# A change to a kernel

A Trainium2 kernel in raw Bass. Each change is traced through the code before it is run; then its result is given, and at the end why.

## The inputs

The reference program's inputs, by name, type and shape:

~~~text
x: float32 [4, 256, 128]
ctx_1024: float32 [4, 64, 128]
mask_BxSxS2_ik0: int32 [4, 256, 64]
mask_SxS2_fk0: float32 [256, 64]
L0_xattn_W_kv: float32 [128, 256]
L0_xattn_b_kv: float32 [256]
L0_xattn_W_q: float32 [128, 128]
L0_xattn_b_q: float32 [128]
L0_xattn_W_o: float32 [128, 128]
L0_xattn_b_o: float32 [128]
L0_ffn_centroids: float32 [16, 128]
L0_ffn_expert_biases: float32 [16]
L0_ffn_Wr: float32 [16, 128, 128]
L0_ffn_br: float32 [16, 128]
L0_ffn_Ws: float32 [2, 128, 128]
L0_ffn_bs: float32 [2, 128]
L1_xattn_ln_gamma: float32 [128]
L1_xattn_ln_beta: float32 [128]
L1_xattn_w_q: float32 [128, 1024]
L1_xattn_w_kv: float32 [128, 2048]
L1_xattn_w_out: float32 [1024, 128]
L1_xattn_b_out: float32 [128]
L1_xattn_gate: float32 [1]
L1_ffn_gate_w: float32 [128, 32]
L1_ffn_shared_gate_w: float32 [128, 256]
L1_ffn_shared_up_w: float32 [128, 256]
L1_ffn_shared_down_w: float32 [256, 128]
L1_ffn_routed_gate_w: float32 [32, 128, 256]
L1_ffn_routed_up_w: float32 [32, 128, 256]
L1_ffn_routed_down_w: float32 [32, 256, 128]
L2_xattn_wq: float32 [128, 128]
L2_xattn_bq: float32 [128]
L2_xattn_wk: float32 [128, 128]
L2_xattn_bk: float32 [128]
L2_xattn_wv: float32 [128, 128]
L2_xattn_bv: float32 [128]
L2_xattn_wo: float32 [128, 128]
L2_xattn_bo: float32 [128]
L2_ffn_g1: float32 [128]
L2_ffn_g2: float32 [128]
L2_ffn_Wq: float32 [128, 128]
L2_ffn_Wkc: float32 [32, 128]
L2_ffn_Wvc: float32 [32, 128]
L2_ffn_Wo: float32 [128, 128]
L2_ffn_Wr: float32 [8, 128]
L2_ffn_expert_bias: float32 [8]
L2_ffn_sW1: float32 [128, 128]
L2_ffn_sW2: float32 [128, 128]
L2_ffn_sW3: float32 [128, 128]
L2_ffn_eW1: float32 [8, 128, 128]
L2_ffn_eW2: float32 [8, 128, 128]
L2_ffn_eW3: float32 [8, 128, 128]
L3_xattn_Wq: float32 [128, 128]
L3_xattn_Wkv: float32 [256, 128]
L3_xattn_Wout: float32 [128, 128]
L3_ffn_centroids: float32 [8, 128]
L3_ffn_ln_g: float32 [8, 128]
L3_ffn_ln_b: float32 [8, 128]
L3_ffn_w1: float32 [8, 128, 512]
L3_ffn_b1: float32 [8, 512]
L3_ffn_w2: float32 [8, 512, 128]
L3_ffn_b2: float32 [8, 128]
~~~

## The kernel

This version passes the check below. Parts that the changes do not touch are left out, as marked.

~~~python
from contextlib import ExitStack
import numpy as np
import concourse.bass as bass
from concourse import mybir
F32 = mybir.dt.float32
BF16 = mybir.dt.bfloat16
I32 = mybir.dt.int32
U32 = mybir.dt.uint32
ALU = mybir.AluOpType
ACT = mybir.ActivationFunctionType
X = mybir.AxisListType.X
P = 128
B, S, D = 4, 256, 128
SC = 64
TILES = B * S // P
# ... lines 16 to 19 left out
LN = (1.0, E5)
LN_LN = (1.0 + E5, E5 * E5)
LN_RMS = (1.0 + E6, E6 * E5)
CONSTS = [("ident", 128), ("count_ge", 128), ("ones", 128), ("headmask2", 2),
# ... lines 24 to 40 left out
WINDOWS = 32 * WINDOW + B * S
# ... lines 42 to 48 left out
        self.handle, self.done = handle, 0
class Program:
    def __init__(self, nc, ctx, dram):
# ... lines 52 to 60 left out
        for name, group in GROUPS:
            if name == "l0f":
                t = self.wmoe[:, EARLY:EARLY + words(group)]
            elif name in ("l2a", "l2f", "l3a"):
# ... lines 65 to 90 left out
        self.ps = ctx.enter_context(nc.psum_tensor("ps", [P, 8, BANK], F32))
# ... lines 92 to 100 left out
def keep_busy(k, pe, times, bank=7, col=0):
# ... lines 102 to 113 left out
def norm_turn(k, outs, turned_src=0, scale=None, bias=None, beside=None, fold=None, keys=None):
    stats, aggr, var, rstd, normed, turned, centred = (k.sig(n) for n in (
        "ln_stats", "ln_aggr", "ln_var", "ln_rstd", "normed", "turned", "centred"))
    low, high = k.sig("xn_low_kept"), k.sig("xn_high_kept")
    st = k.small[:, 0:48].rearrange("p (t s) -> p t s", s=6)
    mv = k.small[:, 48:64].rearrange("p (t s) -> p t s", s=2)
    n = len(outs)
    ve = k.small[:, 64:64 + 8 * n].rearrange("p (o t) -> p o t", o=n)
    rs = k.small[:, 96:96 + 8 * n].rearrange("p (o t) -> p o t", o=n)
# ... lines 123 to 126 left out
    src = k.tiles(outs[turned_src][0])
    with k.nc.Block() as block:
        @block.vector
        def _(dve):
            if keys:
                keys.vector(dve)
            for g in range(2):
# ... lines 134 to 136 left out
                for t in four:
                    dve.wait_ge(stats.handle, stats.done + t + 1)
                    dve.bn_aggr(mv[:, t, :], st[:, t, :]).then_inc(aggr.handle, 1)
                dve.wait_ge(aggr.handle, aggr.done + 4 * g + 4)
                for o in range(n):
                    dve.tensor_scalar(ve[:, o, 4 * g:4 * g + 4], mv[:, 4 * g:4 * g + 4, 1], outs[o][1][0],
                                      outs[o][1][1], ALU.mult, ALU.add).then_inc(var.handle, 1)
            if other is not None:
                dve.tensor_scalar(nm, mv[:, :, 0], -1.0, None, ALU.mult).then_inc(var.handle, 1)
            for t in range(TILES):
                if t % 4 == 0:
                    dve.wait_ge(rstd.handle, rstd.done + t // 4 + 1)
                dve.tensor_scalar(src[:, t, :], x3[:, t, :], mv[:, t, 0:1], rs[:, turned_src, t:t + 1],
                                  ALU.subtract, ALU.mult).then_inc(normed.handle, 1)
# ... lines 151 to 153 left out
            if bias is not None:
                dve.tensor_scalar(k.xnT[:, 512:1024], k.ps[:, 1, :], scale, bias, ALU.mult,
                                  ALU.add).then_inc(high.handle, 1)
            elif scale is not None:
# ... lines 158 to 165 left out
        def _(pool):
            if keys:
                keys.pool(pool)
            for g in range(2):
                pool.wait_ge(var.handle, var.done + n * (g + 1))
                half = k.c["neghalf"][:, None, 0:4].to_broadcast([P, n, 4])
                pool.tensor_tensor(rs[:, :, 4 * g:4 * g + 4], ve[:, :, 4 * g:4 * g + 4], half,
                                   ALU.pow).then_inc(rstd.handle, 1)
            if keys:
                keys.pool_end(pool)
            if fold:
                fold.gate_row(pool)
                fold.attend.pool(pool, normed.handle, normed.done + TILES, fold.gated)
# ... lines 179 to 181 left out
        def _(pe):
            if fold:
                fold.make_keys(pe)
            elif keys:
# ... lines 186 to 188 left out
            for t in range(TILES):
                pe.wait_ge(normed.handle, normed.done + t + 1)
# ... lines 191 to 199 left out
        def _(act):
# ... lines 201 to 205 left out
            if other is not None:
                dst = k.tiles(outs[other][0])
                act.wait_ge(var.handle, var.done + 2 * n + 1)
                for t in range(TILES):
                    act.activation(dst[:, t, :], x3[:, t, :], ACT.Identity, bias=nm[:, t:t + 1]).then_inc(centred.handle, 1)
                act.wait_ge(rstd.handle, rstd.done + 2)
                for t in range(TILES):
                    act.wait_ge(centred.handle, centred.done + t + 1)
                    act.activation(dst[:, t, :], dst[:, t, :], ACT.Copy, scale=rs[:, other, t:t + 1])
            act.wait_ge(turned.handle, turned.done + 4)
            if scale is None:
                act.activation(k.xnT[:, 0:512], k.ps[:, 0, :], ACT.Copy).then_inc(low.handle, 1)
            else:
                act.activation(k.xnT[:, 0:512], k.ps[:, 0, :], ACT.Identity, scale=scale,
                               bias=bias if bias is not None else 0.0).then_inc(low.handle, 1)
# ... lines 221 to 225 left out
    if other is not None:
        var.done += 1
        centred.done += TILES
    rstd.done += 2
    normed.done += TILES
# ... lines 231 to 233 left out
def add_row(k, pool, dst, row):
    d3 = k.tiles(dst)
    return pool.tensor_tensor(d3, d3, row[:, None, :].to_broadcast([P, TILES, D]), ALU.add)
class Heads:
    def __init__(self, k, operands, at):
# ... lines 239 to 247 left out
        self.inv = take(512).rearrange("p (r n) -> p r n", r=2)
    def rows(self, t, g):
        return t[g // 2 * 64:g // 2 * 64 + 64, g % 2]
    def prob(self, b, g, i):
        return self.probs[:, b % 2, 4 * (g % 2) + 2 * (g // 2) + i, :]
class Narrow(Heads):
# ... lines 254 to 261 left out
    def ones(self, i):
        return self.densel[:, i, :]
class Shared(Heads):
    def __init__(self, k, operands, at):
        super().__init__(k, operands, at)
        self.v = self.take(256).rearrange("p (t d) -> p t d", d=32)
        self.row = k.c["ones"][:, 0:32]
# ... lines 269 to 271 left out
    def ones(self, i):
        return self.row
class NarrowKeys:
# ... lines 275 to 280 left out
    def wait(self, eng, sig):
        eng.wait_ge(sig.handle, self.base[sig] + 1)
# ... lines 283 to 290 left out
    def keep(self, act):
        self.wait(act, self.made)
        act.activation(self.a.kT, self.k.ps[:, 2, 0:256], ACT.Identity,
                       bias=self.bk if self.bk is not None else 0.0).then_inc(self.kept.handle, 1)
# ... lines 295 to 297 left out
    def scalar(self, act):
        self.keep(act)
        self.wait(act, self.kept)
        for x in range(2):
            if x not in self.by_vector:
                for m in range(4):
                    dst, src, scale, bias = self.operand(x, m)
                    act.activation(dst, src, ACT.Identity, scale=scale, bias=bias)
    def vector(self, dve):
        pass
    def vector_end(self, dve):
        for x in self.by_vector:
            self.wait(dve, self.kept)
            for m in range(4):
                dst, src, scale, bias = self.operand(x, m)
                dve.tensor_scalar(dst, src, scale, bias, ALU.mult, ALU.add)
# ... lines 314 to 317 left out
    def place_values(self, dve):
        a, bv = self.a, self.bv
        self.wait(dve, self.vmade)
        for par in range(2):
            half = slice(64 * par, 64 * par + 64)
            for i in range(2):
# ... lines 324 to 326 left out
                dst = a.v[half, :, :, i, at:at + 8]
                if bv is None:
                    dve.tensor_copy(dst, src)
                else:
                    row = bv[half, :].rearrange("p (g i two d) -> p g i two d", g=4, i=2, two=2)[:, :, i, par, :]
                    dve.tensor_tensor(dst, src, row[:, None, :, :].to_broadcast([64, B, 4, 8]), ALU.add)
# ... lines 333 to 368 left out
def gather_norm(k, a, wk, bk, wv, bv, gather, rows):
# ... lines 370 to 372 left out
    added, stats, aggr, var, rstd, normed, turned = (k.sig(n) for n in (
        "rows_added", "ln_stats", "ln_aggr", "ln_var", "ln_rstd", "normed", "turned"))
    st = k.small[:, 0:48].rearrange("p (t s) -> p t s", s=6)
    mv = k.small[:, 48:64].rearrange("p (t s) -> p t s", s=2)
    ve, rs = k.small[:, 64:72], k.small[:, 96:104]
# ... lines 378 to 380 left out
    with k.nc.Block() as block:
        @block.tensor
        def _(pe):
# ... lines 384 to 391 left out
            for t in range(5):
                pe.wait_ge(added.handle, added.done + t + 1)
                keep_busy(k, pe, 4)
            pe.wait_ge(added.handle, added.done + 6)
            keep_busy(k, pe, 24)
            for t in range(TILES):
                pe.wait_ge(normed.handle, normed.done + t + 1)
# ... lines 399 to 401 left out
        def _(pool):
            gather[0](pool)
            for at, n in ((0, early), (early, TILES - early)):
                pool.wait_ge(var.handle, var.done + at + n)
                pool.tensor_tensor(rs[:, at:at + n], ve[:, at:at + n], c["neghalf"][:, 0:n],
                                   ALU.pow).then_inc(rstd.handle, 1)
        @block.scalar
        def _(act):
# ... lines 410 to 418 left out
            act.activation(k.small[:, 800:801], c["ones"][:, 0:1], ACT.Exp)
# ... lines 420 to 422 left out
        def _(dve):
# ... lines 424 to 435 left out
            for par in range(2):
                half = slice(64 * par, 64 * par + 64)
                for i in range(2):
# ... lines 439 to 441 left out
                    row = bv[half, :].rearrange("p (g i two d) -> p g i two d", g=4, i=2, two=2)[:, :, i, par, :]
                    dve.tensor_tensor(a.v[half, :, :, i, at:at + 8], src,
                                      row[:, None, :, :].to_broadcast([64, B, 4, 8]), ALU.add)
            def normalise(t):
                dve.wait_ge(rstd.handle, rstd.done + (1 if t < early else 2))
                dve.tensor_scalar(xn3[:, t, :], x3[:, t, :], mv[:, t, 0:1], rs[:, t:t + 1], ALU.subtract,
                                  ALU.mult).then_inc(normed.handle, 1)
            for t in range(TILES):
# ... lines 450 to 452 left out
                dve.tensor_tensor(x3[:, t, :], x3[:, t, :], r3[:, t, :], ALU.add).then_inc(added.handle, 1)
                dve.wait_ge(added.handle, added.done + t + 1)
                dve.bn_stats(st[:, t, :], x3[:, t, :]).then_inc(stats.handle, 1)
                dve.wait_ge(stats.handle, stats.done + t + 1)
                dve.bn_aggr(mv[:, t, :], st[:, t, :]).then_inc(aggr.handle, 1)
                dve.wait_ge(aggr.handle, aggr.done + t + 1)
                dve.tensor_scalar(ve[:, t:t + 1], mv[:, t, 1:2], LN[0], LN[1], ALU.mult, ALU.add).then_inc(var.handle, 1)
            for t in range(TILES):
                normalise(t)
# ... lines 462 to 465 left out
    rstd.done += 2
    for sig in (added, stats, aggr, var, normed, turned):
        sig.done += TILES
def mask_parts(k, dve, split):
# ... lines 470 to 475 left out
    dve.tensor_tensor(rest, k.maskT3, k.mb3[:, 256:512], ALU.subtract).then_inc(split.handle, 1)
# ... lines 477 to 481 left out
    dve.tensor_tensor(k.mb3[low, 256:512], rest[low, :], k.mb3[low, 512:768], ALU.subtract)
class Queries:
# ... lines 484 to 487 left out
    def wait(self, eng, sig, n):
        eng.wait_ge(sig.handle, self.base[sig] + n)
    def scale_bias(self, x):
        return self.k.c["blockmask"][:, x:x + 1], self.bq[:, x:x + 1] if self.bq is not None else 0.0
# ... lines 492 to 496 left out
    def scalar(self, act):
        self.wait(act, self.made, 1)
        for b in range(2):
            for x in range(2):
                scale, bias = self.scale_bias(x)
                ins = act.activation(self.a.queries[:, x, b * S:(b + 1) * S], self.k.ps[:, 6, b * S:(b + 1) * S],
# ... lines 503 to 522 left out
class RotaryQueries:
# ... lines 524 to 528 left out
    def wait(self, eng, sig, n):
        eng.wait_ge(sig.handle, self.base[sig] + n)
    def batches(self, t, b, n):
        return t[:, b * S:(b + n) * S].rearrange("p (b s) -> p b s", s=S)
# ... lines 533 to 546 left out
    def sines(self, dve, b, n):
        sin = self.k.c["sinq"][:, None, :].to_broadcast([P, n, S])
        src = self.k.ps[:, 4 + b // 2, b % 2 * S:(b % 2 + n) * S].rearrange("p (b s) -> p b s", s=S)
# ... lines 550 to 553 left out
    def add(self, eng, b, n):
        for x in range(2):
            q = self.batches(self.a.queries[:, x], b, n)
            ins = eng.scalar_tensor_tensor(q, self.batches(self.a.raw, b, n), self.k.c["blockmask"][:, x:x + 1], q,
                                           ALU.mult, ALU.add)
        return ins
# ... lines 560 to 571 left out
    def pool(self, pool):
        for b, n in ((0, 1), (1, 1), (2, 2)):
            self.wait(pool, self.rot, b // 2 + 1)
            raw = self.batches(self.a.raw, b, n)
            pool.tensor_tensor(raw, raw, self.k.c["cosq"][:, None, :].to_broadcast([P, n, S]),
# ... lines 577 to 583 left out
class SharedQueries:
# ... lines 585 to 588 left out
    def wait(self, eng, sig, n):
        eng.wait_ge(sig.handle, self.base[sig] + n)
    def tensor(self, pe):
        k = self.k
        for bank, w, h in ((6, self.wq, 0), (4, self.wk, 0), (5, self.wk, 1), (7, self.wq, 1)):
# ... lines 594 to 604 left out
    def keep_queries(self, act, at, n):
        for x in range(2):
            dst, src = self.query(x, at, n)
            ins = act.activation(dst, src, ACT.Copy, scale=self.k.c["blockmask"][:, x:x + 1])
        ins.then_inc(self.by_act.handle, 1)
    def scalar(self, act):
        self.wait(act, self.made, 1)
        self.keep_queries(act, 0, S)
        self.keep_queries(act, S, S)
        self.wait(act, self.made, 3)
        for x in range(2):
            dst, src, scale, bias = self.key(x, 1)
            ins = act.activation(dst, src, ACT.Identity, scale=scale, bias=bias)
# ... lines 618 to 620 left out
    def vector(self, dve):
        self.wait(dve, self.made, 2)
        for x in range(2):
            dst, src, scale, bias = self.key(x, 0)
            ins = dve.tensor_scalar(dst, src, scale, bias, ALU.mult, ALU.add)
# ... lines 626 to 644 left out
class TurnAfter:
    GROUPS = ((0, 4), (4, 6), (6, 8))
    def __init__(self, k, src, eps, other=None, other_eps=None, gain=None, load=None):
        self.load = load
        self.k, self.src, self.eps, self.other, self.other_eps, self.gain = k, k.tiles(src), eps, other, other_eps, gain
        (self.stats, self.aggr, self.square, self.var, self.rstd, self.normed, self.turned, self.centred) = (k.sig(n) for n in (
            "tile_stats", "tile_aggr", "tile_square", "tile_var", "tile_rstd", "tile_normed", "tile_turned", "tile_centred"))
        self.st = k.small[:, 0:48].rearrange("p (t s) -> p t s", s=6)
        self.mv = k.small[:, 48:64].rearrange("p (t s) -> p t s", s=2)
        n = self.n = 1 if other is None else 2
        self.ve = k.small[:, 64:64 + 8 * n].rearrange("p (o t) -> p o t", o=n)
        self.rs = k.small[:, 96:96 + 8 * n].rearrange("p (o t) -> p o t", o=n)
        self.nm = k.small[:, 112:120]
        self.dst = k.tiles(k.xn)
        self.base = {g: g.done for g in (self.stats, self.aggr, self.square, self.var, self.rstd, self.normed,
                                         self.turned, self.centred)}
    def wait(self, eng, sig, n):
        eng.wait_ge(sig.handle, self.base[sig] + n)
    def tile_stats(self, dve, t):
        for i in (t, t + 1):
            dve.bn_stats(self.st[:, i, :], self.src[:, i, :]).then_inc(self.stats.handle, 1)
        for i in (t, t + 1):
            self.wait(dve, self.stats, i + 1)
            dve.bn_aggr(self.mv[:, i, :], self.st[:, i, :]).then_inc(self.aggr.handle, 1)
    def deviate(self, dve, g):
        a, b = self.GROUPS[g]
        self.wait(dve, self.aggr, b)
        mean, var = self.mv[:, a:b, 0], self.mv[:, a:b, 1]
        if self.eps[0] is None:
            dve.tensor_tensor(self.ve[:, 0, a:b], mean, mean, ALU.mult).then_inc(self.square.handle, 1)
            self.wait(dve, self.square, g + 1)
            dve.scalar_tensor_tensor(self.ve[:, 0, a:b], self.ve[:, 0, a:b], self.eps[1], var, ALU.add,
                                     ALU.add).then_inc(self.var.handle, 1)
            return
        if self.other is not None:
            dve.tensor_scalar(self.nm[:, a:b], mean, -1.0, None, ALU.mult)
# ... lines 681 to 695 stand in the diff
            dve.wait_ge(k.load_sem[self.load], 16)
        for bank, at, n in ((1, 512, 6), (2, 768, 8)):
            self.wait(dve, self.turned, n)
            if self.gain is None:
                dve.tensor_copy(k.xnT[:, at:at + 256], k.ps[:, bank, 0:256])
            else:
                dve.tensor_scalar(k.xnT[:, at:at + 256], k.ps[:, bank, 0:256], self.gain, None, ALU.mult)
    def pool(self, pool):
        for g, (a, b) in enumerate(self.GROUPS):
# ... lines 705 to 710 stand in the diff
            self.wait(pe, self.normed, t + 1)
            bank, at = (t // 4, t % 4) if t < 6 else (2, t - 6)
            pe.transpose(k.ps[:, bank, at * P:(at + 1) * P], self.dst[:, t, :], k.c["ident"]).then_inc(self.turned.handle, 1)
            if t in (3, 5):
                keep_busy(k, pe, 4, bank=3)
        keep_busy(k, pe, 4, bank=3)
    def other_norm(self, act, g):
        dst, (a, b) = self.k.tiles(self.other), self.GROUPS[g]
        self.wait(act, self.var, g + 1)
        for t in range(a, b):
            act.activation(dst[:, t, :], self.src[:, t, :], ACT.Identity,
                           bias=self.nm[:, t:t + 1]).then_inc(self.centred.handle, 1)
        self.wait(act, self.rstd, g + 1)
        for t in range(a, b):
            self.wait(act, self.centred, t + 1)
            act.activation(dst[:, t, :], dst[:, t, :], ACT.Copy, scale=self.rs[:, 1, t:t + 1])
    def scalar(self, act):
        k = self.k
        if self.other is not None:
            self.other_norm(act, 0)
        if self.load:
            act.wait_ge(k.load_sem[self.load], 16)
        self.wait(act, self.turned, 4)
        if self.gain is None:
            act.activation(k.xnT[:, 0:512], k.ps[:, 0, :], ACT.Copy)
        else:
            act.activation(k.xnT[:, 0:512], k.ps[:, 0, :], ACT.Identity, scale=self.gain)
        if self.other is not None:
            self.other_norm(act, 1)
            self.other_norm(act, 2)
    def count(self):
        for sig, n in ((self.stats, TILES), (self.aggr, TILES), (self.square, 0 if self.eps[0] is not None else 3),
                       (self.var, 3), (self.rstd, 3), (self.normed, TILES), (self.turned, TILES),
                       (self.centred, 0 if self.other is None else TILES)):
            sig.done += n
def attend(k, a, q, scale, wo, dst, mask=(), row=None, load=None, keys=None, after=None):
    scored, topped, turned, tkept, made, expd, summed, weighed, inverted, normed, out_made, added, based = (
        k.sig(n) for n in ("scored", "topped", "tops_turned", "tops_kept", "st_made", "expd", "probs_summed", "pv_done",
                           "recipd", "o_done", "wo_made", "wo_added", "row_based"))
    counts = {scored: TILES, topped: TILES, turned: TILES, tkept: TILES, made: 2 * B, expd: 2 * B, summed: B, weighed: B,
              inverted: B, normed: B, out_made: B, added: B, based: 1 if row is not None else 0}
    base = {s: s.done for s in counts}
    tops = k.tops[:, :].rearrange("p (t g c) -> p t g c", g=4, c=32)
# ... lines 754 to 759 stand in the diff
        @block.tensor
        def _(pe):
            def scores_by_token(t):
                b, bank = t // 2, 2 * (t % 2)
                q.ready(pe, t)
                if t >= 2:
                    wait(pe, topped, t - 1)
                for m, (by_key, ident) in enumerate(mask):
                    for n in range(2):
                        pe.matmul(k.ps[:, bank + n, :], by_key(b, t % 2 * P, P), ident, start=m == 0, stop=False,
                                  skip_group_check=True)
                for x in range(2):
                    for g in (x, 2 + x):
                        ins = pe.matmul(k.ps[:, bank + g // 2, (1 - x) * S:(2 - x) * S],
                                        a.rows(a.queries, g)[:, t * P:(t + 1) * P], a.rows(a.keys, g)[:, b, :],
                                        start=not mask, stop=True, skip_group_check=True)
                ins.then_inc(scored.handle, 1)
            def turn_tops(t):
                wait(pe, topped, t + 1)
                if t >= 4:
                    wait(pe, tkept, t - 3)
                pe.transpose(k.ps[:, 4 + t % 4, t // 4 * P:(t // 4 + 1) * P], k.tops[:, t * P:(t + 1) * P],
                             k.c["ident"]).then_inc(turned.handle, 1)
            def scores_by_key(b, x):
                if b:
                    wait(pe, expd, 2 * b + x - 1)
                for m, (by_key, ident) in enumerate(mask):
                    for n in range(2):
                        pe.matmul(k.ps[:, 2 * x + n, :].rearrange("p (i n) -> p i n", i=2), ident[:, 0:P],
                                  by_key(b, 0, S)[:, None, :].to_broadcast([P, 2, S]), start=m == 0, stop=False,
                                  skip_group_check=True)
                for i in range(2):
                    for g in (x, 2 + x):
                        ins = pe.matmul(k.ps[:, 2 * x + g // 2, i * S:(i + 1) * S],
                                        a.rows(a.keys, g)[:, b, i * P:(i + 1) * P],
                                        a.rows(a.queries, g)[:, b * S:(b + 1) * S], start=not mask, stop=True,
                                        skip_group_check=True)
                ins.then_inc(made.handle, 1)
            def weigh(b):
# ... lines 799 to 809 stand in the diff
                for i in range(2):
                    for g, quad in enumerate(QUADS):
                        ins = pe.matmul(k.ps[quad, 4, 0:S], a.value(b, g, i), a.prob(b, g, i), start=i == 0,
                                        stop=i == 1)
                ins.then_inc(weighed.handle, 1)
            def project(b):
                wait(pe, normed, b + 1)
                if b < 2:
                    wait(pe, tkept, 7 + b)
                else:
                    wait(pe, added, b - 1)
                for tl in range(2):
                    ins = pe.matmul(k.ps[:, 6 + b % 2, tl * P:(tl + 1) * P], a.oT[:, b % 2, tl * P:(tl + 1) * P], wo,
                                    start=True, stop=True)
                ins.then_inc(out_made.handle, 1)
            q.tensor(pe)
            for t in range(TILES):
                scores_by_token(t)
                if t:
                    turn_tops(t - 1)
            wait(pe, tkept, 2)
# ... lines 831 to 845 stand in the diff
        @block.vector
        def _(dve):
            q.vector(dve)
            if keys:
                keys.place_values(dve)
            for t in range(TILES):
                wait(dve, scored, t + 1)
                dve.tensor_reduce(tops[:, t, :, 0:a.per],
# ... lines 854 to 884 stand in the diff
            q.pool(pool)
            if row is not None:
                add_row(k, pool, dst, row).then_inc(based.handle, 1)
            if after:
                after.pool(pool)
        @block.scalar
        def _(act):
            def keep_tops(t):
                wait(act, turned, t + 1)
                for at, quad in enumerate(QUADS):
                    ins = act.activation(a.queries[quad, 1 - at % 2, t * P:(t + 1) * P],
                                         k.ps[quad, 4 + t % 4, t // 4 * P:(t // 4 + 1) * P], ACT.Copy)
                ins.then_inc(tkept.handle, 1)
            def exps(b, x):
                wait(act, made, 2 * b + x + 1)
                if b >= 2:
                    wait(act, weighed, b - 1)
                act.activation(a.probs[:, b % 2, 4 * x:4 * x + 4, :].rearrange("p (n i) s -> p n i s", n=2),
                               k.ps[:, 2 * x:2 * x + 2, :].rearrange("p n (i s) -> p n i s", i=2), ACT.Exp,
                               scale=scale).then_inc(expd.handle, 1)
            q.scalar(act)
            for t in range(TILES - 1):
                keep_tops(t)
# ... lines 908 to 913 left out
            if after:
                after.scalar(act)
    q.count()
    if after:
        after.count()
    for s, n in counts.items():
        s.done += n
class Wide:
    def __init__(self, k):
# ... lines 923 to 932 left out
        self.inv = k.small[:, 384:512].rearrange("p (t h) -> p t h", h=H)
class FoldWide:
# ... lines 935 to 995 left out
    def keep_even_keys(self, act):
        for n in range(4):
            act.wait_ge(self.kfold.handle, n + 1)
            dst, src = self.folded_keys(n, 0)
            act.activation(dst, src, ACT.Copy).then_inc(self.keven.handle, 1)
    def keep_odd_keys(self, dve):
        for n in range(4):
            dve.wait_ge(self.kfold.handle, n + 1)
            dst, src = self.folded_keys(n, 1)
            dve.tensor_copy(dst, src).then_inc(self.kodd.handle, 1)
# ... lines 1006 to 1041 left out
    def gate_row(self, pool):
        row = self.k.c["a1bo"]
        pool.wait_ge(self.tanh.handle, 1)
        pool.tensor_scalar(row, row, self.a.gate, None, ALU.mult).then_inc(self.gated.handle, 1)
class AttendWide:
    def __init__(self, k, a, scale, row, dst, after):
        self.k, self.a, self.scale, self.row, self.d3, self.after = k, a, scale, row, k.tiles(dst), after
        (self.scored, self.topped, self.less, self.expd, self.summed, self.inverted, self.normed, self.turned,
         self.kept, self.made, self.added, self.based) = (k.sig(n) for n in (
# ... lines 1051 to 1063 left out
    def tensor(self, pe, values_kept):
        k, a = self.k, self.a
        for u in range(3, TILES + 4):
            if 4 <= u < TILES:
                self.scores(pe, u)
            if u < TILES + 3:
# ... lines 1070 to 1074 left out
                pe.wait_ge(self.normed.handle, t + 1)
# ... lines 1076 to 1079 left out
            if u >= 4:
# ... lines 1081 to 1084 left out
                if t >= 2:
                    pe.wait_ge(self.added.handle, t - 1)
# ... lines 1087 to 1090 left out
        keep_busy(k, pe, 6, bank=3)
        self.after.tensor(pe)
    def vector(self, dve, values_made):
        k, a = self.k, self.a
        for u in range(TILES + 5):
# ... lines 1096 to 1098 left out
                dve.tensor_reduce(a.top[:, u], s, X, ALU.max).then_inc(self.topped.handle, 1)
            if 1 <= u < TILES + 1:
                t = u - 1
                dve.wait_ge(self.expd.handle, t + 1)
                dve.tensor_reduce(a.sum[:, t], self.e(t), X, ALU.add).then_inc(self.summed.handle, 1)
                dve.wait_ge(self.summed.handle, t + 1)
                dve.reciprocal(a.inv[:, t], a.sum[:, t]).then_inc(self.inverted.handle, 1)
            if u < TILES:
                dve.wait_ge(self.topped.handle, u + 1)
                if u in (2, 3):
                    dve.wait_ge(values_made.handle, 2 * u)
                if u >= 4:
                    dve.wait_ge(self.turned.handle, u - 3)
                dve.tensor_tensor(self.e(u), s, a.top[:, u, :, None].to_broadcast([P, H, SC]),
                                  ALU.subtract).then_inc(self.less.handle, 1)
            if u >= 5:
                t = u - 5
                dve.wait_ge(self.made.handle, t + 1)
                if t == 0:
                    dve.wait_ge(self.based.handle, 1)
                dve.tensor_tensor(self.d3[:, t, :], k.ps[:, 6 + t % 2, 0:P], self.d3[:, t, :],
                                  ALU.add).then_inc(self.added.handle, 1)
                if t % 2:
                    dve.wait_ge(self.added.handle, t + 1)
# ... lines 1123 to 1133 stand in the diff
        pool.wait_ge(gated.handle, 1)
        pool.tensor_tensor(self.d3, self.d3, self.row[:, None, :].to_broadcast([P, TILES, D]),
                           ALU.add).then_inc(self.based.handle, 1)
        for t in range(TILES):
# ... lines 1138 to 1143 stand in the diff
        act.activation(self.e(u), self.e(u), ACT.Exp, scale=self.scale).then_inc(self.expd.handle, 1)
    def scalar(self, act):
        for u in range(3, TILES + 3):
            t = u - 3
            act.wait_ge(self.turned.handle, t + 1)
            if t >= 2:
                act.wait_ge(self.made.handle, t - 1)
            act.activation(self.a.pT[t % 2].rearrange("p (n q) -> p n q", n=2), self.k.ps[:, 4:6, :],
                           ACT.Copy).then_inc(self.kept.handle, 1)
            if u < TILES:
                self.exps(act, u)
        self.after.scalar(act)
        self.after.count()
def first_argmax(dve, step, n, val, top, hot, tmp, desc, e):
    shape = [P, TILES, e]
    d = desc[:, None, 0:e].to_broadcast(shape)
    dve.tensor_reduce(top, val, X, ALU.max).then_inc(step, 1)
    dve.wait_ge(step, n + 1)
    dve.tensor_tensor(hot, val, top[:, :, None].to_broadcast(shape), ALU.is_equal).then_inc(step, 1)
    dve.wait_ge(step, n + 2)
    dve.tensor_tensor(hot, hot, d, ALU.mult).then_inc(step, 1)
    dve.wait_ge(step, n + 3)
    dve.tensor_reduce(tmp, hot, X, ALU.max).then_inc(step, 1)
# ... lines 1167 to 1170 left out
def make_logits(k, pe, w, e, made, bank=0):
    for t in range(TILES):
        ins = pe.matmul(k.ps[:, bank, t * e:(t + 1) * e], k.xnT[:, t * P:(t + 1) * P], w, start=True, stop=True)
    ins.then_inc(made.handle, 1)
def softmax_top2(k, w, lg, e, bias, hot1, hot2, p1, p2, scratch, beside=None):
# ... lines 1176 to 1180 left out
    with k.nc.Block() as block:
# ... lines 1182 to 1184 left out
        def _(dve):
# ... lines 1186 to 1192 left out
            dve.tensor_tensor(v, v, tmp[:, :, None].to_broadcast(shape), ALU.subtract).then_inc(s, 1)
# ... lines 1194 to 1196 left out
            dve.reciprocal(tmp, tmp).then_inc(s, 1)
# ... lines 1198 to 1227 left out
    step, turned, made = k.sig("lin_step"), k.sig("turned"), k.sig("lin_made")
# ... lines 1229 to 1301 left out
def routing(k, gate, e, w, score, rows=None, scatter=None, stage=None):
# ... lines 1303 to 1313 left out
    with nc.Block() as block:
        @block.vector
        def _(dve):
# ... lines 1317 to 1324 left out
            dve.reciprocal(score, score).then_inc(s, 1)
# ... lines 1326 to 1351 left out
            if stage is not None:
                dve.wait_ge(s, n + 13)
                stage[0](dve)
        if rows is not None:
            @block.gpsimd
            def _(pool):
                pool.wait_ge(step.handle, n0 + 8)
                pool.tensor_tensor(k.tiles(rows), k.tiles(k.xn), score[:, :, None].to_broadcast([P, TILES, D]),
                                   ALU.mult)
        if scatter is not None:
# ... lines 1362 to 1367 left out
        def _(act):
# ... lines 1369 to 1372 left out
            if stage is not None:
# ... lines 1374 to 1406 left out
def fill_route_constants(k, w, dve):
    dve.memset(w["one256"], 1.0)
    dve.tensor_copy(w["geb"], k.c["count_ge"])
    dve.tensor_copy(w["oneb"], k.c["ones"])
# ... lines 1411 to 1470 left out
def stage_owners(k, w, a, e, kind, eng, copy, tiles):
    each = 768 if e == 32 else 1032
    wm = k.wmoe[:, 0:e * each].rearrange("p (e n) -> p e n", e=e)
    _, owner = k.nc.values_load_multi_w_load_instructions(
        w["wi"][0:1, 32:32 + TILES - 1], engines=(kind,), min_val=0, max_val=e - 1,
        skip_runtime_bounds_check_because="routing() makes the table of sums of counts and of comparisons")
    for i in tiles:
        copy(eng, a.stage[i], wm[:, owner[i], :])
def walk_experts(k, w, a, e, layer, loaded, wait_sorted, store_half):
# ... lines 1480 to 1484 left out
    turned, xs_low, xs_high, tokens, up, act_done, hid, down, kept, back, y_low, y_high = (k.sig(n) for n in (
        "turned", "xs_low_kept", "xs_high_kept", "tokens_staged", "up_made", "silu_done", "hidden",
        "down_made", "yt_kept", "y_turned", "y_low_kept", "y_high_kept"))
# ... lines 1488 to 1491 left out
    def wait(eng, sig, m):
        eng.wait_ge(sig.handle, base[sig] + m)
    def table(eng, kind, at, m, top):
        _, values = nc.values_load_multi_w_load_instructions(
            wi[0:1, at:at + m], engines=(kind,), min_val=0, max_val=top,
            skip_runtime_bounds_check_because="routing() makes the table of sums of counts and of comparisons")
# ... lines 1498 to 1506 left out
    ACTE, DVE = mybir.EngineType.Activation, mybir.EngineType.DVE
    with nc.Block() as block:
# ... lines 1509 to 1556 left out
        def _(act):
# ... lines 1558 to 1581 left out
            for i in range(n + 2):
                if i < n:
                    silu(i) if gated else relu(i)
                if i >= 2:
# ... lines 1586 to 1588 left out
                    elif j == tiles:
                        keep(j, slice(0, P))
                    else:
                        first, = table(act, ACTE, j - tiles, 1, B * S)
# ... lines 1593 to 1596 left out
        def _(dve):
            def stage_tokens(i):
# ... lines 1599 to 1602 left out
                elif i == tiles:
                    at = slice(0, P)
                else:
                    first, = table(dve, DVE, i - tiles, 1, B * S)
# ... lines 1607 to 1650 left out
class TopTwoGates:
    def __init__(self, k, w, bias, xl):
        self.k, self.w, self.bias, self.xl = k, w, bias, xl
        (self.step, self.made, self.expd, self.grown, self.based) = (k.sig(n) for n in (
            "gate_step", "logits_made", "gate_exp", "gate_ratio", "x_plus_xl"))
        self.base = {g: g.done for g in (self.step, self.made, self.expd, self.grown, self.based)}
# ... lines 1657 to 1661 left out
    def wait(self, eng, sig, n):
        eng.wait_ge(sig.handle, self.base[sig] + n)
    def tensor(self, pe):
        make_logits(self.k, pe, self.w, 8, self.made, 6)
    def pool(self, pool):
        k = self.k
        pool.tensor_tensor(k.x[:, :], k.x[:, :], self.xl, ALU.add).then_inc(self.based.handle, 1)
# ... lines 1669 to 1673 left out
    def first(self, dve):
# ... lines 1675 to 1681 left out
        dve.tensor_tensor(v, v, tmp[:, :, None].to_broadcast(shape), ALU.subtract).then_inc(s, 1)
# ... lines 1683 to 1685 left out
        dve.reciprocal(tmp, tmp).then_inc(s, 1)
# ... lines 1687 to 1690 left out
    def second(self, dve):
# ... lines 1692 to 1695 left out
        dve.tensor_tensor(self.p2, self.p2, self.p1, ALU.subtract).then_inc(s, 1)
    def gates(self, dve):
# ... lines 1698 to 1701 left out
        dve.reciprocal(self.p1, self.p1).then_inc(s, 1)
# ... lines 1703 to 1710 left out
    def count(self):
        for sig, n in ((self.step, 24), (self.made, 1), (self.expd, 1), (self.grown, 1), (self.based, 1)):
            sig.done += n
class Windows:
    BUFFERS = 16
    def __init__(self, k):
# ... lines 1717 to 1719 left out
        self.first, self.groups, self.owners = 32 // n, WINDOWS // P, B * S // WINDOW - 1
# ... lines 1721 to 1747 left out
def route_windows(k, gate, a, rows):
# ... lines 1749 to 1754 left out
    with nc.Block() as block:
        @block.vector
        def _(dve):
            s = step.handle
            dve.tensor_copy(a.geb, c["count_ge"])
            dve.tensor_copy(a.oneb, c["ones"])
# ... lines 1761 to 1769 left out
            dve.reciprocal(a.score, a.score).then_inc(s, 1)
# ... lines 1771 to 1782 left out
            dve.scalar_tensor_tensor(a.start, a.start, float(e * WINDOW), a.at, ALU.add, ALU.subtract).then_inc(s, 1)
# ... lines 1784 to 1797 left out
        def _(pool):
            pool.wait_ge(step.handle, n0 + 10)
            pool.tensor_tensor(k.tiles(rows), k.tiles(k.xn), a.score[:, :, None].to_broadcast([P, TILES, D]), ALU.mult)
# ... lines 1801 to 1827 left out
def scatter_windows(k, a, rows, windows):
# ... lines 1829 to 1836 left out
    def sync_part(sp):
        sp.wait_ge(sent.handle, at[0] + 16 * TILES)
        dst, src = a.rows.rearrange("p (t d) -> p t d", d=D), windows.rearrange("(t p) d -> p t d", p=P)
        for i in range(3):
            part = slice(cuts[i], cuts[i + 1])
            sp.dma_start(dst[:, part, :], src[:, part, :]).then_inc(back[i].handle, 16)
# ... lines 1843 to 1849 left out
def gather_windows(k, a, windows, rows):
# ... lines 1851 to 1858 left out
    def store(sp, i):
        part = slice(*a.parts[i][1:])
        sp.dma_start(windows.rearrange("(t p) d -> p t d", p=P)[:, part, :],
                     a.rows.rearrange("p (t d) -> p t d", d=D)[:, part, :]).then_inc(stored.handle, 16)
# ... lines 1863 to 1868 left out
def walk_windows(k, a, wait_group, store):
# ... lines 1870 to 1873 left out
    rows = a.rows.rearrange("p (t d) -> p t d", d=D)
    turned, xkept, up, silud, hid, hturned, hkept, down, ykept, staged, staged2 = (k.sig(m) for m in (
        "rows_turned", "xt_kept", "up_made", "silu_done", "hidden", "hidden_turned", "hidden_kept", "down_made", "y_kept",
        "owner_staged", "last_owner_staged"))
    base = {g: g.done for g in (turned, xkept, up, silud, hid, hturned, hkept, down, ykept, staged, staged2)}
    last = a.owners - 3
    def wait(eng, sig, m):
        eng.wait_ge(sig.handle, base[sig] + m)
# ... lines 1882 to 1889 left out
    def owners(kind, tile, m):
        _, values = nc.values_load_multi_w_load_instructions(
            a.owni[0:1, tile - 1:tile - 1 + m], engines=(kind,), min_val=0, max_val=31,
            skip_runtime_bounds_check_because="route_windows() makes the table of sums of comparisons")
# ... lines 1894 to 2021 left out
def swiglu_dense(k, experts, wg, wu, wd, ft, weights, dst, beside=None, gating=None):
# ... lines 2023 to 2027 left out
    d3 = k.tiles(dst)
    items = [(e, half) for e in experts for half in range(2)]
    with nc.Block() as block:
# ... lines 2031 to 2071 left out
        def _(dve):
# ... lines 2073 to 2079 left out
            def add_up(m):
                e, half = items[m]
                dve.wait_ge(down.handle, b[down] + m + 1)
                for q in range(4):
# ... lines 2084 to 2088 left out
                    if wt is None:
                        dve.tensor_tensor(d3[:, t, :], src, d3[:, t, :], ALU.add).then_inc(acc.handle, 1)
                    else:
                        dve.scalar_tensor_tensor(d3[:, t, :], src, wt, d3[:, t, :], ALU.mult, ALU.add).then_inc(acc.handle, 1)
            if gating:
                gating.first(dve)
            for i in range(len(items)):
# ... lines 2096 to 2101 left out
                if gating and i == 1:
                    gating.wait(dve, gating.based, 1)
# ... lines 2104 to 2121 left out
def build(nc, dram):
    with ExitStack() as ctx:
# ... lines 2124 to 2128 left out
        mask0 = [(lambda b, at, n: k.mb[:, b * S + at:b * S + at + n], k.i64big[:, :])]
# ... lines 2130 to 2137 left out
        def load_experts(sp):
            sp.dma_start(k.wmoe[:, EARLY:L1M], dram["moe1"][:, EARLY:L1M]).then_inc(k.load_sem["moe1b"], 16)
            sp.dma_start(dram["windows_in"].rearrange("(t p) d -> p t d", p=P),
                         k.zero[:, None, :].to_broadcast([P, WINDOWS // P, D])).then_inc(k.load_sem["zeros"], 16)
# ... lines 2142 to 2172 left out
        attend(k, a, q, 8 ** -0.5, c["a2wo"], k.x, (), c["a2bo"], load_layer_3,
               after=TurnAfter(k, k.x, LN_RMS, xl, LN, c["f2g1"], "l2f"))
        q = SharedQueries(k, shared, c["f2wkc"], c["f2wvc"], c["f2wq"])
        attend(k, shared, q, 32 ** -0.5, c["f2wo"], xl, after=TurnAfter(k, xl, (None, 1e-6), gain=c["f2g2"]))
# ... lines 2177 to 2185 left out
        attend(k, a, Queries(k, a, c["a3wq"], None), D ** -0.5, c["a3wo"], k.x, mask3, keys=keys,
               after=TurnAfter(k, k.x, LN, xs, LN_LN))
# ... lines 2188 to 2190 left out
        def stage_by_vector(dve):
            dve.wait_ge(k.load_sem["moe3"], 16)
            stage_owners(k, w, a, 8, mybir.EngineType.DVE, dve, lambda eng, dst, src: eng.tensor_copy(dst, src),
                         range(0, TILES - 1, 2))
        def stage_by_scalar(act):
            act.wait_ge(k.load_sem["moe3"], 16)
            stage_owners(k, w, a, 8, mybir.EngineType.Activation, act,
                         lambda eng, dst, src: eng.activation(dst, src, ACT.Copy), range(1, TILES - 1, 2))
# ... lines 2199 to 2201 left out
        based, summed, stored = k.sig("x_based"), k.sig("x_summed"), k.sig("stored")
        with nc.Block() as block:
            block.gpsimd(gather[0])
            @block.vector
            def _(dve):
                x3 = k.tiles(k.x)
                dve.tensor_tensor(k.x[:, :], k.x[:, :], k.xn[:, :], ALU.add).then_inc(based.handle, 1)
                dve.wait_ge(based.handle, based.done + 1)
# ... lines 2210 to 2220 left out
def shape_constants():
# ... lines 2222 to 2225 left out
    f["ones"] = np.ones((P, P))
    f["headmask2"] = r[:, None] // 64 == np.arange(2)
    quad, block = r[:, None] // 32 % 2, np.repeat(np.arange(2), 4)[None, :]
    f["blockmask"] = quad == np.arange(2)
    f["keyscale"] = (quad == block) & (r[:, None] % 32 // 8 == np.tile(np.arange(4), 2)[None, :])
    f["keybias"] = -1.0 * ((quad != block) & (r[:, None] % 32 == np.tile(np.arange(4), 2)[None, :]))
    f["keybias1"] = -1.0 * ((quad != np.arange(2)) & (r[:, None] % 32 == 0))
# ... lines 2233 to 2237 left out
    ang = (np.arange(S, dtype=np.float32)[None, :] * freqs[(r % 8) // 2][:, None]).astype(np.float32)
# ... lines 2239 to 2248 left out
def kernel(**i):
# ... lines 2250 to 2264 left out
    wkv, bkv = i["L0_xattn_W_kv"].reshape(D, H, 2, 8), i["L0_xattn_b_kv"].reshape(H, 2, 8)
    f["a0wk"], f["a0wv"] = wkv[:, :, 0].reshape(D, D), wkv[:, :, 1].reshape(D, D)
    f["a0bk"], f["a0bv"] = bkv[:, 0].reshape(D, 1), rows(bkv[:, 1])
    f["a0wq"], f["a0bq"] = i["L0_xattn_W_q"], np.where(f["blockmask"] > 0, i["L0_xattn_b_q"].reshape(D, 1), 0.0)
# ... lines 2269 to 2275 left out
    f["a1bo"], f["a1g"], f["a1b"] = rows(i["L1_xattn_b_out"]), i["L1_xattn_ln_gamma"].reshape(D, 1), i["L1_xattn_ln_beta"].reshape(D, 1)
# ... lines 2277 to 2283 left out
    f["a2bk"], f["a2bq"], f["a2bv"] = i["L2_xattn_bk"].reshape(D, 1), i["L2_xattn_bq"].reshape(D, 1), rows(i["L2_xattn_bv"])
    f["f2g1"], f["f2g2"] = i["L2_ffn_g1"].reshape(D, 1), i["L2_ffn_g2"].reshape(D, 1)
# ... lines 2286 to 2288 left out
        both = np.concatenate([i[f"L2_ffn_eW{n}"], i[f"L2_ffn_sW{n}"][None]])
        f[f"f2w{n}"] = by_in(both.transpose(0, 2, 1))
    f["a3wk"], f["a3wv"] = i["L3_xattn_Wkv"][:D].T, i["L3_xattn_Wkv"][D:].T
# ... lines 2292 to 2298 left out
    arrays["moe1"] = by_in(np.concatenate([
        i["L1_ffn_routed_gate_w"], i["L1_ffn_routed_up_w"],
        i["L1_ffn_routed_down_w"].reshape(32, 2, P, D).transpose(0, 2, 1, 3).reshape(32, P, 256)], 2))
    arrays["moe3"] = by_in(np.concatenate([
        i["L3_ffn_w1"], i["L3_ffn_w2"].reshape(8, 4, P, D).transpose(0, 2, 1, 3).reshape(8, P, 512),
# ... lines 2304 to 2306 left out
    arrays["x"] = by_tile(i["x"].reshape(B * S, D))
    arrays["ctx"] = np.repeat(i["ctx_1024"].transpose(2, 0, 1)[:, :, None, :], 2, 2).reshape(D, 2 * B * SC)
    arrays["mask0"] = i["mask_BxSxS2_ik0"].transpose(2, 0, 1).reshape(SC, B * S)
# ... lines 2310 to 2314 left out
    dram["out"] = nc.dram_tensor("out", [P, TILES * D], F32, kind="ExternalOutput").ap()
    dram["scratch0"] = nc.dram_tensor("sorted_in", [B * S, D], F32, kind="Internal").ap()
    for name in ("windows_in", "windows_out"):
        dram[name] = nc.dram_tensor(name, [WINDOWS, D], F32, kind="Internal").ap()
    dram["scratch1"] = nc.dram_tensor("sorted_out", [B * S, D], F32, kind="Internal").ap()
# ... lines 2320 to 2322 left out
    return out.reshape(P, TILES, D).transpose(1, 0, 2).reshape(B, S, D)
~~~

## The check

Each version is built for the chip and then run in the instruction-level simulator with its race detector on. The run must end, and the outputs must be finite and agree with the reference within bounds. A version can fail by a data race, a semaphore race, a deadlock, NaN or inf, wrong values, a read of memory that it has not written, or a refusal by the build. The simulator fills memory that was never written with NaN and refuses most reads of bytes that still belong to an earlier tile. The race detector takes semaphore waits and drains, with what follows from them, as order. Queue order serves between TensorE's matmuls and transposes, except in the row-tile case below; on another engine it does not order a compute instruction's write after an earlier compute instruction's read, whatever the distance. It also counts as data races, when nothing orders them, two engines on one PSUM bank and 32-partition quadrant, reads included; two matmuls from different row tiles of one tiling mode into one bank and quadrant; and two Pool instructions in which different Q7 cores both read or both write the same 16 partitions, the cores being counted from each operand's start partition. A wait on an engine's compute instruction covers its earlier compute instructions. Most reads of SBUF or PSUM bytes last written under another tensor's name are refused, padding included.

## Change 1, to the kernel above

~~~diff
--- before.py
+++ after.py
@@ -681,15 +681,15 @@
             dve.tensor_scalar(self.ve[:, 1, a:b], var, self.other_eps[0], self.other_eps[1], ALU.mult, ALU.add)
         dve.tensor_scalar(self.ve[:, 0, a:b], var, self.eps[0], self.eps[1], ALU.mult,
                           ALU.add).then_inc(self.var.handle, 1)
-    def normalise(self, dve, g):
-        self.wait(dve, self.rstd, g + 1)
+    def normalise(self, pool, g):
+        self.wait(pool, self.rstd, g + 1)
         for t in range(*self.GROUPS[g]):
             if self.eps[0] is None:
-                dve.tensor_scalar(self.dst[:, t, :], self.src[:, t, :], self.rs[:, 0, t:t + 1], None,
-                                  ALU.mult).then_inc(self.normed.handle, 1)
+                pool.tensor_scalar(self.dst[:, t, :], self.src[:, t, :], self.rs[:, 0, t:t + 1], None,
+                                   ALU.mult).then_inc(self.normed.handle, 1)
             else:
-                dve.tensor_scalar(self.dst[:, t, :], self.src[:, t, :], self.mv[:, t, 0:1], self.rs[:, 0, t:t + 1],
-                                  ALU.subtract, ALU.mult).then_inc(self.normed.handle, 1)
+                pool.tensor_scalar(self.dst[:, t, :], self.src[:, t, :], self.mv[:, t, 0:1], self.rs[:, 0, t:t + 1],
+                                   ALU.subtract, ALU.mult).then_inc(self.normed.handle, 1)
     def keep_last(self, dve):
         k = self.k
         if self.load:
@@ -705,6 +705,7 @@
             self.wait(pool, self.var, g + 1)
             half = self.k.c["neghalf"][:, None, 0:b - a].to_broadcast([P, self.n, b - a])
             pool.tensor_tensor(self.rs[:, :, a:b], self.ve[:, :, a:b], half, ALU.pow).then_inc(self.rstd.handle, 1)
+            self.normalise(pool, g)
     def tensor(self, pe):
         k = self.k
         for t in range(TILES):
@@ -754,6 +755,8 @@
     d3 = k.tiles(dst)
     def wait(eng, sig, n):
         eng.wait_ge(sig.handle, base[sig] + n)
+    def sums(b):
+        return k.ps[:, 5 if b < B - 1 else 0, 0:S]
     with k.nc.Block() as block:
         if load:
             block.sync(load)
@@ -799,11 +802,11 @@
                 wait(pe, expd, 2 * b + 2)
                 if b == 0:
                     wait(pe, tkept, 6)
-                else:
+                elif b < B - 1:
                     wait(pe, inverted, b)
                 for i in range(2):
                     for g, quad in enumerate(QUADS):
-                        ins = pe.matmul(k.ps[quad, 5, 0:S], a.ones(i), a.prob(b, g, i), start=i == 0, stop=i == 1)
+                        ins = pe.matmul(sums(b)[quad], a.ones(i), a.prob(b, g, i), start=i == 0, stop=i == 1)
                 ins.then_inc(summed.handle, 1)
                 if b:
                     wait(pe, normed, b)
@@ -831,15 +834,16 @@
             scores_by_key(0, 0)
             turn_tops(TILES - 1)
             scores_by_key(0, 1)
-            for b in range(1, B + 2):
-                if b < B:
-                    wait(pe, tkept, 2 * b + 2)
-                    scores_by_key(b, 0)
-                    scores_by_key(b, 1)
-                if b < B + 1:
-                    weigh(b - 1)
+            for b in range(1, B):
+                wait(pe, tkept, 2 * b + 2)
+                scores_by_key(b, 0)
                 if b >= 2:
                     project(b - 2)
+                scores_by_key(b, 1)
+                weigh(b - 1)
+            weigh(B - 1)
+            project(B - 2)
+            project(B - 1)
             if after:
                 keep_busy(k, pe, 6, bank=3)
                 after.tensor(pe)
@@ -854,31 +858,29 @@
                                   k.ps[:, 2 * (t % 2):2 * (t % 2) + 2, :].rearrange("p n (g m s) -> p (n g) m s", g=2,
                                                                                     m=a.per), X,
                                   ALU.max).then_inc(topped.handle, 1)
+            def add(b):
+                wait(dve, out_made, b + 1)
+                if b == 0 and row is not None:
+                    wait(dve, based, 1)
+                x = d3[:, 2 * b:2 * b + 2, :]
+                dve.tensor_tensor(x, k.ps[:, 6 + b % 2, 0:S].rearrange("p (t d) -> p t d", d=D), x,
+                                  ALU.add).then_inc(added.handle, 1)
+                if after:
+                    wait(dve, added, b + 1)
+                    after.tile_stats(dve, 2 * b)
+                    if b:
+                        after.deviate(dve, b - 1)
             for b in range(B + 1):
                 if b < B:
                     wait(dve, summed, b + 1)
-                    dve.reciprocal(a.inv[:, b % 2, :], k.ps[:, 5, 0:S]).then_inc(inverted.handle, 1)
+                    dve.reciprocal(a.inv[:, b % 2, :], sums(b)).then_inc(inverted.handle, 1)
                     wait(dve, inverted, b + 1)
                     wait(dve, weighed, b + 1)
                     dve.tensor_tensor(a.oT[:, b % 2, :], a.inv[:, b % 2, :], k.ps[:, 4, 0:S],
                                       ALU.mult).then_inc(normed.handle, 1)
-                if b >= 1:
-                    wait(dve, out_made, b)
-                    if b == 1 and row is not None:
-                        wait(dve, based, 1)
-                    x = d3[:, 2 * b - 2:2 * b, :]
-                    dve.tensor_tensor(x, k.ps[:, 6 + (b - 1) % 2, 0:S].rearrange("p (t d) -> p t d", d=D), x,
-                                      ALU.add).then_inc(added.handle, 1)
-                    if after:
-                        wait(dve, added, b)
-                        after.tile_stats(dve, 2 * b - 2)
-                        if b >= 2:
-                            after.deviate(dve, b - 2)
-                        if b == 3:
-                            after.normalise(dve, 0)
+                if b != B - 2:
+                    add(b - 1 if b >= B - 1 else b)
             if after:
-                after.normalise(dve, 1)
-                after.normalise(dve, 2)
                 after.keep_last(dve)
         @block.gpsimd
         def _(pool):
@@ -1123,11 +1125,6 @@
                     self.after.tile_stats(dve, t - 1)
                     if t >= 3:
                         self.after.deviate(dve, (t - 3) // 2)
-                if t == 5:
-                    dve.wait_ge(self.turned.handle, TILES)
-                    self.after.normalise(dve, 0)
-        self.after.normalise(dve, 1)
-        self.after.normalise(dve, 2)
         self.after.keep_last(dve)
     def pool(self, pool, normed, done, gated):
         pool.wait_ge(normed, done)
@@ -1138,6 +1135,7 @@
             pool.wait_ge(self.inverted.handle, t + 1)
             pool.tensor_tensor(self.e(t), self.e(t), self.a.inv[:, t, :, None].to_broadcast([P, H, SC]),
                                ALU.mult).then_inc(self.normed.handle, 1)
+        pool.wait_ge(self.turned.handle, TILES)
         self.after.pool(pool)
     def exps(self, act, u):
         act.wait_ge(self.less.handle, u + 1)
~~~

### Trace

1. The diff, in order.
 - `normalise` moves from VectorE to Pool. It reads `src`, `mv`, `rs`, writes `k.xn`, and increments `tile_normed`.
 - `TurnAfter.pool` calls it after each `pow`.
 - `sums(b)`: bank 5 for b=0..2, bank 0 for b=3.
 - `weigh`: the `inverted` wait is dropped for b=3, and the sums go to `sums(b)[quad]`.
 - The TensorE loop is reordered, with `project(b-2)` between the two `scores_by_key` calls.
 - The VectorE loop is reordered round `add(b)`; its normalise calls go.
 - `AttendWide.vector` loses its `turned` wait and normalise calls; `AttendWide.pool` gains the wait before `after.pool`.

2. The TensorE order by hand, B=4: sk(0,0), turn_tops(7), sk(0,1); b=1: sk(1,0), sk(1,1), weigh(0); b=2: sk(2,0), project(0), sk(2,1), weigh(1); b=3: sk(3,0), project(1), sk(3,1), weigh(2); then weigh(3), project(2), project(3). Every call occurs once and in rising order, so `made`, `summed`, `weighed` and `out_made` keep their meaning.

3. The VectorE order: `if b != B - 2: add(b - 1 if b >= B - 1 else b)` gives recip/mult 0, add(0), recip/mult 1, add(1), recip/mult 2, recip/mult 3, add(2), and at b=4 add(3). The adds run 0,1,2,3, so `added` reaching b+1 after add(b) is right.

4. Can these orders lock?
 - add(0) waits `out_made` 1. project(0) needs `normed` 1, given by mult 0 before add(0), and `tkept` 7, from ScalarE's first seven keeps, ahead of the exps. sk(2,0) before it needs `expd` 3, and exps(1,0) needs no `weighed`.
 - add(1) waits `out_made` 2. project(1) needs `normed` 2 (mult 1, already issued) and `tkept` 8, which TensorE had waited for at b=3. sk(3,0) needs `expd` 5, whose exps(2,0) needs `weighed` 1.
 - sk(3,1) needs `expd` 6. weigh(2) needs `expd` 6, `inverted` 2, `normed` 2, all earlier.
 - weigh(3) needs `expd` 8 (exps(3,x) wants `weighed` 2) and `normed` 3 from mult 2, which waits only for weigh(2).
 - project(2) wants `added` 1, project(3) `added` 2 and `normed` 4.
 - add(0) also waits `based`, from Pool's `add_row`, which precedes `after.pool`; nothing printed there waits on a later add.
 No cycle is found. The exps order itself is in lines 908-913, left out; the waits above need the (b,x) order that the semaphore counts assume.

5. Bank 0 for `sums(3)`. The earlier users are sk(3,0) (banks 0 and 1) and exps(3,0) reading them. `wait(pe, expd, 2 * b + 2)` at b=3 is 8, which covers expd 7. The first matmul of each quadrant has `start=i == 0`; the Trainium skill's PSUM page says this clears the written bits per bank and quadrant, and nothing else accumulates in bank 0 then. Reader: the reciprocal after `summed` 4. Next writer: `after.tensor` puts tiles 0..3 in bank 0. It follows project(3), which waits `normed` 4; mult 3 waited `inverted` 4 first. That closes bank 0, and ScalarE reads it only after `after.turned` 4. `sums(b)[quad]` indexes only dim 0 of an access pattern, giving the quadrant's 32 partitions.

6. Bank 5: weigh(1) waits `inverted` 1, weigh(2) `inverted` 2. Bank 4: weigh(b) waits `normed` b before its second half. Banks 6 and 7: project(0) and project(1) wait `tkept` 7 and 8, project(2) and (3) the adds that read the bank. `keep_busy(..., bank=3)` follows expd 8. No two engines share a bank unordered.

7. SBUF double buffers on VectorE. Recip 2 writes `inv[0]`, read by mult 0: `summed` 3 follows weigh(1)'s `normed` 1 wait. Recip 3 writes `inv[1]`: weigh(2) waited `normed` 2 before `summed` 4. Mult 2 overwrites `oT[0]` read by project(0): add(0) waited `out_made` 1. Mult 3 overwrites `oT[1]`: add(1) waited `out_made` 2. This is the reason for the early adds, and it holds.

8. `deviate` follows: add(1) calls deviate(0), wanting `aggr` 4, given by tile_stats(0) and (2); add(2) wants 6; add(3) wants 8. Good.

9. Pool's normalise. Does Pool see `src` and `mv`? It waits `var` g+1, incremented by VectorE after the aggr waits, themselves after the `added` wait, so both are covered. `rs` is Pool's own: `self.wait(pool, self.rstd, g + 1)` closes that. VectorE meanwhile writes `mv` of later tiles, disjoint bytes. All operands start at partition 0 over the same 128, so each core keeps its partitions. The operands are SBUF with [P,1] scalars, and `gate_row` already uses `pool.tensor_scalar`. The GPSIMD page bars PSUM; nothing here is PSUM. TensorE's transposes wait `normed` t+1, now from Pool.

10. Is `k.xn` free when Pool writes it? In `attend`, VectorE's normalise(0) formerly came after mult 3, hence after `weighed` 4. Now it can run after deviate(0), while weigh(2) and weigh(3) read `probs`. The printed lines of `attend` read `a.*`, `k.tops`, `k.xnT`-derived operands and `wo`, never `k.xn`. Whether some `a` buffer is carved from `xn` lies in left-out lines; no printed line shows it. The `norm_turn` transposes, which read `xn`, lie in earlier blocks than `attend`.

11. AttendWide: the removed `dve.wait_ge(self.turned.handle, TILES)` reappears on Pool, ahead of every xn write of `normalise`. Can it lock? The eighth transpose needs Pool's eighth `normed`, issued before that wait, and ScalarE and VectorE steps that need nothing from `after.pool`. VectorE goes on to deviate(2) at t=7 without Pool. `keep_last` then waits `after.turned` 6 and 8, from TensorE after Pool. `after.tensor` reaches banks 0-3 only after `var`, later in VectorE's order than every score read (u<8, with deviate(0) at u=8).

12. ScalarE's `other_norm` comes after its exps as before; `var` and `rstd` still order `nm` and `rs`. The early var changes only timing.

13. Weighing: no printed line leaves a fault. The riskiest new accesses are `sums(3)` in bank 0, closed by `wait(pe, expd, 2 * b + 2)` and project(3)'s `normed` 4, and Pool's early write of `xn`, closed in the wide case by `pool.wait_ge(self.turned.handle, TILES)`; in `attend` it rests on no printed reader. A pass is expected, with an alias of `xn` as the remaining chance of a data race.

Verdict before the run: it passes the check (chance of passing: 77 in 100).

### Result

The version passed the check. It also gave the right result on a Trainium2 chip.

## Why change 1 passed

A near version failed with a data race:

~~~text
PsumBankConflict: PSUM bank conflict (core 0): PE WRITE(ps) and the earlier DVE READ(ps) both use PSUM bank 5, partitions 0-31, and nothing orders them: the earlier instruction is DVE instruction #62 and engine PE is only synchronized with DVE instructions through #55.
Prior Instruction I-545 : DVE Reciprocal wait:S[probs_summed]>=3 out=[dt.float32@work_set+8704:[[11264, 128], [1, 256]]] in=[dt.float32@ps_set+2560:[[4096, 128], [1, 256]]]  update:S[recipd]++1
[cut]
~~~

From that version to this one:

~~~diff
--- before.py
+++ after.py
@@ -757,5 +757,5 @@
         eng.wait_ge(sig.handle, base[sig] + n)
     def sums(b):
-        return k.ps[:, 5, b % 2 * S:(b % 2 + 1) * S]
+        return k.ps[:, 5 if b < B - 1 else 0, 0:S]
     with k.nc.Block() as block:
         if load:
@@ -803,6 +803,6 @@
                 if b == 0:
                     wait(pe, tkept, 6)
-                if b >= 2:
-                    wait(pe, inverted, b - 1)
+                elif b < B - 1:
+                    wait(pe, inverted, b)
                 for i in range(2):
                     for g, quad in enumerate(QUADS):
~~~

The change was most exposed at `weigh(3)`, which now directly follows `weigh(2)`. Its sums matmuls run before the block that waits `normed` 3, so nothing TensorE has waited for by then covers the `reciprocal` of b=2, which reads the sums of `weigh(2)` in bank 5.

The line that keeps this right is `return k.ps[:, 5 if b < B - 1 else 0, 0:S]`. The last sums go to bank 0, whose scores `exps(3,0)` has read: `wait(pe, expd, 2 * b + 2)` is 8 there. The next printed writer of bank 0, `after.tensor`, comes after `project(3)`, whose wait for `normed` 4 follows the `reciprocal` of b=3.

The near version alternated halves of bank 5 and waited `inverted` b-1, that is 2 at b=3. Its message names a `Reciprocal` waiting `probs_summed` >= 3, the one of b=2, at ps column 2560, bank 5's start. The unnamed PE write is likely `weigh(3)` in the other half. There `weigh(1)` and `weigh(2)` were covered by the `normed` waits of `project(0)` and `project(1)` ahead of them.

The rule is the PSUM page's: two engines collide on one bank and quadrant even at disjoint columns. The message applies it.

The trace in hindsight. Steps 2 and 5 decided it: the order with weigh(3) directly after weigh(2), and bank 0 closed by `expd` 8 and `normed` 4.

One false step: step 7 says "This is the reason for the early adds". The `oT` overwrites are ordered without them. The `reciprocal` ahead of mult 2 waits `summed` 3, from `weigh(2)`, which TensorE issues after `project(0)` and `project(1)`; `summed` 4 covers mult 3 likewise.

Step 6 lists the waits for bank 5 but does not say why `weigh(3)` leaves it.

Step 4 leaned on the left-out exps order, and step 10 on left-out lines for an alias of `k.xn`; the pass shows no race from either in this run.

To carry over. When TensorE calls are reordered so that two writers of one PSUM bank run back to back, check that the second has waited for the other engine's read of the first's result; writing the other half of the bank does not remove the conflict.
